# A change to a kernel

A Trainium2 kernel in Tile. Each change is traced through the code before it is run; then its result is given, and at the end why.

## The reference

~~~python
import numpy as np
import jax
import jax.numpy as jnp
def _softmax(x, axis=-1):
    return jax.nn.softmax(x, axis=axis)
def _gelu(x):
    return jax.nn.gelu(x, approximate=True)
def _silu(x):
    return jax.nn.silu(x)
def _sigmoid(x):
    return jax.nn.sigmoid(x)
def _layernorm(x, axis=-1, eps=1e-05):
    m = jnp.mean(x, axis=axis, keepdims=True)
    v = jnp.var(x, axis=axis, keepdims=True)
    return (x - m) / jnp.sqrt(v + eps)
def _scatter_add(tgt, idx, src, axis=0):
    return tgt.at[idx].add(src)
def _segment_sum(src, seg, n):
    return jax.ops.segment_sum(src, seg, n)
kernel_name = 'mk_prb_d1_jaxref_r8_bfec6f'
def setup_inputs(seed: int=0):
    np.random.seed(seed)
    _w = jnp.asarray
    def _L0_attn_setup():
        import jax, jax.numpy as jnp
        import numpy as np
        HEAD_NUM = 16
        NEG_BIG = 1000000.0
        key = jax.random.key(seed)
        ks = jax.random.split(key, 5)
        E = 128
        B, S = (1, 512)
        x = jax.random.normal(ks[0], (B, S, E), dtype=jnp.float32)
        W1 = jax.random.normal(ks[1], (E, 3 * E), dtype=jnp.float32) * (1.0 / np.sqrt(E))
        b1 = jax.random.normal(ks[2], (3 * E,), dtype=jnp.float32) * 0.02
        Wp = jax.random.normal(ks[3], (E, E), dtype=jnp.float32) * (1.0 / np.sqrt(E))
        bp = jax.random.normal(ks[4], (E,), dtype=jnp.float32) * 0.02
        return {'x': x, 'W1': W1, 'b1': b1, 'Wp': Wp, 'bp': bp}
    _L0_attn_in = _L0_attn_setup()
    def _L0_ffn_setup():
        import jax, jax.numpy as jnp
        import numpy as np
        TOP_K = 2
        def _ffn(x, gw, uw, dw):
            return jax.nn.silu(x @ gw.T) * (x @ uw.T) @ dw.T
        key = jax.random.key(seed)
        ks = jax.random.split(key, 8)
        w = lambda k, shape: jax.random.normal(k, shape, jnp.float32) * 0.02
        return dict(x=jax.random.normal(ks[0], (4, 256, 128), jnp.float32), gate_w=w(ks[1], (8, 128)), expert_gate=w(ks[2], (8, 352, 128)), expert_up=w(ks[3], (8, 352, 128)), expert_down=w(ks[4], (8, 128, 352)), shared_gate=w(ks[5], (352, 128)), shared_up=w(ks[6], (352, 128)), shared_down=w(ks[7], (128, 352)))
    _L0_ffn_in = _L0_ffn_setup()
    _d = {'L0_attn_x': _L0_attn_in['x'], 'L0_attn_W1': _L0_attn_in['W1'], 'L0_attn_b1': _L0_attn_in['b1'], 'L0_attn_Wp': _L0_attn_in['Wp'], 'L0_attn_bp': _L0_attn_in['bp'], 'L0_ffn_gate_w': _L0_ffn_in['gate_w'], 'L0_ffn_expert_gate': _L0_ffn_in['expert_gate'], 'L0_ffn_expert_up': _L0_ffn_in['expert_up'], 'L0_ffn_expert_down': _L0_ffn_in['expert_down'], 'L0_ffn_shared_gate': _L0_ffn_in['shared_gate'], 'L0_ffn_shared_up': _L0_ffn_in['shared_up'], 'L0_ffn_shared_down': _L0_ffn_in['shared_down']}
    _x0 = _d['L0_attn_x']
    _d['L0_attn_x'] = jax.random.normal(jax.random.fold_in(jax.random.key(seed), 1), (8, 512, 128), dtype=_x0.dtype)
    del _x0
    return _d
def reference(L0_attn_x, L0_attn_W1, L0_attn_b1, L0_attn_Wp, L0_attn_bp, L0_ffn_gate_w, L0_ffn_expert_gate, L0_ffn_expert_up, L0_ffn_expert_down, L0_ffn_shared_gate, L0_ffn_shared_up, L0_ffn_shared_down):
    def _L0_attn_ref(x, W1, b1, Wp, bp):
        import jax, jax.numpy as jnp
        import numpy as np
        HEAD_NUM = 16
        NEG_BIG = 1000000.0
        B, S, E = x.shape
        H = HEAD_NUM
        d = E // H
        dk = jnp.asarray(d, x.dtype) ** 0.5
        h = x @ W1 + b1
        h = jnp.swapaxes(h.reshape(B, S, H, 3 * d), 1, 2)
        q, k, v = (h[..., :d], h[..., d:2 * d], h[..., 2 * d:])
        w = jnp.einsum('bhqd,bhkd->bhqk', q, k) / dk
        mask = jnp.tril(jnp.ones((S, S), dtype=x.dtype))
        w = jax.nn.softmax(w * mask - (1.0 - mask) * NEG_BIG, axis=-1)
        a = jnp.einsum('bhqk,bhkd->bhqd', w, v)
        a = jnp.swapaxes(a, 1, 2).reshape(B, S, E)
        return a @ Wp + bp
    def _L0_ffn_ref(x, gate_w, expert_gate, expert_up, expert_down, shared_gate, shared_up, shared_down):
        import jax, jax.numpy as jnp
        import numpy as np
        TOP_K = 2
        def _ffn(x, gw, uw, dw):
            return jax.nn.silu(x @ gw.T) * (x @ uw.T) @ dw.T
        B, S, H = x.shape
        xf = x.reshape(-1, H)
        T = xf.shape[0]
        E = expert_gate.shape[0]
        shared = _ffn(xf, shared_gate, shared_up, shared_down)
        logits = xf @ gate_w.T
        probs = jax.nn.softmax(logits, axis=-1)
        topw, topi = jax.lax.top_k(probs, TOP_K)
        topw = topw / (topw.sum(-1, keepdims=True) + 1e-20)
        comb = jnp.zeros((T, E), xf.dtype).at[jnp.arange(T)[:, None], topi].add(topw)
        def body(acc, ws):
            gw, uw, dw, wcol = ws
            return (acc + _ffn(xf, gw, uw, dw) * wcol[:, None], None)
        routed, _ = jax.lax.scan(body, jnp.zeros_like(xf), (expert_gate, expert_up, expert_down, comb.T))
        return (shared + routed).reshape(B, S, H)
    x = L0_attn_x
    xn = _layernorm(x, axis=-1)
    x = x + _L0_attn_ref(xn, L0_attn_W1, L0_attn_b1, L0_attn_Wp, L0_attn_bp) + _L0_ffn_ref(xn, L0_ffn_gate_w, L0_ffn_expert_gate, L0_ffn_expert_up, L0_ffn_expert_down, L0_ffn_shared_gate, L0_ffn_shared_up, L0_ffn_shared_down)
    return x
_drawn_inputs = setup_inputs
def setup_inputs(seed=0):
    import zlib
    import numpy as np
    out = dict(_drawn_inputs(seed))
    spreads = {}
    factors = {'L0_attn_b1': 17.328,
     'L0_attn_bp': 15.961,
     'L0_ffn_gate_w': 8.0,
     'L0_ffn_expert_gate': 8.0,
     'L0_ffn_expert_up': 8.0,
     'L0_ffn_expert_down': 8.0,
     'L0_ffn_shared_gate': 5.959,
     'L0_ffn_shared_up': 5.908,
     'L0_ffn_shared_down': 5.937}
    for name, (base, spread) in spreads.items():
        noise = np.random.default_rng([zlib.crc32(name.encode()), seed]).standard_normal(out[name].shape)
        drawn = base * np.exp(spread * noise) if base else spread * noise
        out[name] = jnp.asarray(drawn.astype(out[name].dtype))
    for name, factor in factors.items():
        out[name] = (out[name] * factor).astype(out[name].dtype)
    return out
~~~

## The kernel

This version passes the check below. Lines that stand in the diff are not repeated here, as marked.

~~~python
import struct
from contextlib import ExitStack
from functools import partial
import concourse.bass as bass
import concourse.tile as tile
from concourse import mybir
from concourse.bass import ds, ts
from concourse.masks import make_identity
from concourse._compat import with_exitstack
F32 = mybir.dt.float32
I32 = mybir.dt.int32
BF16 = mybir.dt.bfloat16
AF = mybir.ActivationFunctionType
ALU = mybir.AluOpType
AX = mybir.AxisListType
PSUM = bass.MemoryType.PSUM
PE = mybir.EngineType.PE
DRAM = bass.MemoryType.DRAM
SYNC = mybir.DependencyInfo(mybir.DependencyClass.Sync, mybir.DependencyReason.DATA)
P = 128
B, S, E = 8, 512, 128
H, D = 16, 8
NC = S // P
NT = B * NC
NG = H // 4
HH = H // 2
# ... lines 27 to 42 stand in the diff
QK = 9 * D
@with_exitstack
def attn_moe_kernel(
    ctx: ExitStack,
    tc: tile.TileContext,
    x: bass.AP,
    w1q: bass.AP,
    w1k: bass.AP,
    bq: bass.AP,
    bk: bass.AP,
    w1v: bass.AP,
    bv: bass.AP,
    wp: bass.AP,
    bp: bass.AP,
    gate_w: bass.AP,
    w_exp: bass.AP,
    out: bass.AP,
):
    nc = tc.nc
    const = ctx.enter_context(tc.tile_pool(name="const", bufs=1))
    eps_sb = const.tile([P, 1], F32, name="eps_sb")
    nc.vector.memset(eps_sb, EPS)
    x_sb = const.tile([P, NT, E], F32, name="x_sb")
    w1q_sb = const.tile([E, P], F32, name="w1q_sb")
    w1k_sb = const.tile([E, P], F32, name="w1k_sb")
    bq_sb = const.tile([P, 1], F32, name="bq_sb")
    bk_sb = const.tile([P, 1], F32, name="bk_sb")
    w1v_sb = const.tile([E, H * D], F32, name="w1v_sb")
    bv_sb = const.tile([P, H, D], F32, name="bv_sb")
    gate_sb = const.tile([E, NE], F32, name="gate_sb")
    ws_sb = const.tile([P, 3 * FP], F32, name="ws_sb")
    wp_sb = const.tile([E, E], F32, name="wp_sb")
    bp_sb = const.tile([P, E], F32, name="bp_sb")
    def load_x(b):
        nc.sync.dma_start(x_sb[:, ts(b, NC), :], x[b].rearrange("(c p) e -> p c e", p=P))
    root = const.tile([P, 1], F32, name="root")
    nc.scalar.activation(root, eps_sb, AF.Sqrt)
    load_x(0)
    nc.sync.dma_start(w1q_sb, w1q)
    nc.sync.dma_start(w1k_sb, w1k)
    nc.scalar.dma_start(gate_sb, gate_w)
    nc.scalar.dma_start(bq_sb, bq)
    nc.scalar.dma_start(bk_sb, bk)
    nc.scalar.dma_start(w1v_sb, w1v)
    load_x(1)
    nc.sync.dma_start(bv_sb.rearrange("p h d -> p (h d)"), bv.to_broadcast([P, H * D]))
    for b in range(2, B):
        load_x(b)
    nc.sync.dma_start(ws_sb, w_exp[NE])
    ident = const.tile([P, P], F32, name="ident")
    make_identity(nc, ident)
    v_ext = []
    for i in range(NV):
        t = const.tile([P, NC, H, 32], F32, name=f"v_ext{i}")
        v_ext.append(t)
    qs, ks = [], []
    for i in range(NU):
        q = const.tile([P, HH, S], BF16, name=f"qs{i}")
        k = const.tile([P, HH, S], BF16, name=f"ks{i}")
        qs.append(q)
        ks.append(k)
    nc.gpsimd.memset(ks[0][64:96].rearrange("p h s -> p (h s)").bitcast(F32), PAIR_OF_ONES)
    for t in v_ext:
        nc.gpsimd.memset(t, 0.0)
        nc.gpsimd.memset(t[:, :, :, D : D + 1], 1.0)
    mask_q = const.tile([P, P], BF16, name="mask_q")
    mask_k = const.tile([P, P], BF16, name="mask_k")
    for m, sign in ((mask_q, 1), (mask_k, -1)):
        nc.gpsimd.memset(m, 0.0)
        nc.gpsimd.affine_select(
            out=m, in_=m, pattern=[[-sign, P]], compare_op=ALU.is_ge, fill=MASKED,
            base=0, channel_multiplier=sign,
        )
    ident16 = const.tile([P, P], BF16, name="ident16")
    nc.scalar.copy(ident16, ident)
    ones16 = const.tile([P, P], BF16, name="ones16")
    nc.gpsimd.memset(ones16, 1.0)
    before = const.tile([P, P], BF16, name="before")
    nc.gpsimd.affine_select(
        out=before, in_=ones16, pattern=[[1, P]], compare_op=ALU.is_gt, fill=0.0,
        base=0, channel_multiplier=-1,
    )
    count_i = const.tile([P, NB], I32, name="count_i")
    nc.gpsimd.iota(count_i, pattern=[[1, NB]], base=0, channel_multiplier=0)
    rank = const.tile([P, NE], F32, name="rank")
    for e in range(NE):
        nc.vector.memset(rank[:, e : e + 1], float(NE - e))
    upto = const.tile([P, NE, NE], F32, name="upto")
    nc.gpsimd.memset(upto, 1.0)
    nc.gpsimd.affine_select(
        out=upto, in_=upto, pattern=[[1, NE], [-1, NE]], compare_op=ALU.is_ge, fill=0.0,
        base=0, channel_multiplier=0,
    )
    xnT = const.tile([E, NT * P], F32, name="xnT")
    rows_attT = const.tile([P, NT * P], F32, name="rows_attT")
    rows = rows_attT.rearrange("p (t e) -> p t e", e=E)
    attT = rows_attT
    weight = const.tile([P, TOPK, NT], F32, name="weight")
    slot = const.tile([P, TOPK, NT], I32, name="slot")
    expert = const.tile([P, NB], I32, name="expert")
    dram1 = ctx.enter_context(tc.tile_pool(name="dram1", bufs=1, space=DRAM))
    slots = dram1.tile([NB * BLK, E], F32, name="slots")
    results = dram1.tile([NB * BLK, E], F32, name="results")
    def pool(name, bufs, **kw):
        return ctx.enter_context(tc.tile_pool(name=name, bufs=bufs, **kw))
    dram = pool("scratch", 2, space=DRAM)
    qk = pool("qk", 1)
    at = pool("at", 2)
    pr = pool("prob", 4)
    hid = pool("hid", 2)
    res = pool("res", 3)
    w_ps = pool("w_ps", 1, space=PSUM)
    m_ps = pool("m_ps", 1, space=PSUM)
    av_ps = pool("av_ps", 1, space=PSUM)
    gu_ps = pool("gu_ps", 1, space=PSUM)
    mi_ps = pool("mi_ps", 2, space=PSUM)
    def misc(shape, name, dtype=F32):
        return mi_ps.tile(shape, dtype, tag="mi", name=name)
    a_sb, in_dram, parts_of = {}, {}, {}
    def project_qk(b, i):
        if i == 0:
            p_new = qk.tile([P, 2, 3, S], BF16, name="parts")
            r_new = qk.tile([P, 2, S], F32, name="rest")
            parts_of[b] = p_new, r_new
        parts, rest = parts_of[b]
# ... lines 168 to 174 stand in the diff
        nc.scalar.copy(parts[:, i, 1, :], rest[:, i, :])
        nc.vector.tensor_tensor(parts[:, i, 2, :], rest[:, i, :], parts[:, i, 1, :], ALU.subtract)
        if i == 0:
            dq = dram.tile([3, D * H, S], BF16, name="dq")
            nc.sync.dma_start(dq.rearrange("p m s -> m p s"), parts[:, 0])
            in_dram[b] = (dq.rearrange("p (d h) s -> (p d) h s", h=H),)
        else:
            dk = dram.tile([5, D * H, S], BF16, name="dk")
# ... lines 183 to 188 stand in the diff
            nc.tensor.matmul(
                ps[:, c].rearrange("p h d -> p (h d)"),
                lhsT=xnT[:, ts(b * NC + c, P)], rhs=w1v_sb, start=True, stop=True,
            )
        nc.vector.tensor_tensor(
            v_ext[b % NV][:, :, :, :D], ps,
            bv_sb.unsqueeze(1).to_broadcast([P, NC, H, D]), ALU.add,
        )
    def fetch(u):
        b, half = divmod(u, 2)
        heads = ds(half * HH, HH)
        rows_q, rows_k = in_dram[b]
# ... lines 201 to 207 stand in the diff
        if queries:
            lhsT, rhs = q[:QK, ts(i, P)], k[:QK, : (i + 1) * P]
        else:
            lhsT, rhs = k[: QK + 3, ts(i, P)], q[: QK + 3, i * P :]
        nc.tensor.matmul(out_, lhsT=lhsT, rhs=rhs, start=True, stop=False)
    def masked(out_, m):
        nc.tensor.matmul(out_, lhsT=ident16, rhs=m, start=False, stop=True)
    TILES = [("wide", 0), ("wide", 2), ("mixed", 0), ("mixed", 2), ("half", 0)]
    NTILES = len(TILES)
    def fill(n, kind, j, queries):
        ps = (m_ps if queries else w_ps).tile([P, 2, S], F32, name="sc" if queries else "scT")
        m = mask_q if queries else mask_k
        by_width = {(i + 1) * P if queries else S - i * P: i for i in range(NC)}
        def diagonal(w):
            return w - P if queries else 0
        for t in range(2):
            if kind == "half":
                for u in range(2):
                    scores(ps[:, t, ts(u, 2 * P)], n, 2 * t + u, by_width[2 * P], queries)
                    at_ = u * 2 * P + diagonal(2 * P)
                    masked(ps[:, t, at_ : at_ + P], m)
                continue
            at_ = 0
            for w in (S,) if kind == "wide" else (3 * P, P):
                scores(ps[:, t, at_ : at_ + w], n, j + t, by_width[w], queries)
                d = at_ + diagonal(w)
                masked(ps[:, t, d : d + P], m)
                at_ += w
        return ps
    row_max = {}
    def maxima(n, kind, j):
        ps = fill(n, kind, j, True)
        if (kind, j) == TILES[0]:
            m_new = at.tile([P, 4, NC], F32, name="row_max")
            row_max[n] = m_new
        m = row_max[n]
        if kind == "wide":
            found = [(ps, m[:, j : j + 2, 3])]
        elif kind == "mixed":
            found = [
                (ps[:, :, : 3 * P], m[:, j : j + 2, 2]),
                (ps[:, :, 3 * P :], m[:, j : j + 2, 0]),
            ]
# ... lines 251 to 257 stand in the diff
        rest = at.tile([P, 16], F32, name="m_rest")
        nc.vector.scalar_tensor_tensor(parts[:, 0], m, -2.0, m, ALU.mult, ALU.add)
        nc.vector.scalar_tensor_tensor(rest, m, -1.0, parts[:, 0], ALU.mult, ALU.subtract)
        nc.vector.scalar_tensor_tensor(parts[:, 1], rest, 2.0, rest, ALU.mult, ALU.subtract)
        nc.vector.tensor_tensor(parts[:, 2], rest, parts[:, 1], ALU.subtract)
        return parts
    def shift(n, parts):
        ps = misc([48, P], "mT_ps", BF16)
        nc.tensor.transpose(ps, parts.rearrange("p r m -> p (r m)"), ident16)
        mT = at.tile([48, P], BF16, name="mT")
        nc.vector.tensor_copy(mT, ps)
        for r in range(3):
            nc.sync.dma_start(
                qs[n // 2 % NU][QK + r : QK + r + 1, ts(n % 2, 4), :].rearrange(
                    "o h (c s) -> o (h c) s", s=P
                ),
                mT[ts(r, 16)],
            )
    def weigh(n, kind, j):
        ps = fill(n, kind, j, False)
        pT = pr.tile([P, 2, S], F32, name="pT")
        nc.scalar.activation(pT, ps, AF.Exp, scale=D**-0.5)
        return pT
    def attend(n, tiles, av):
        b, g = divmod(n, NG)
        def add(jj, c, weights):
            nc.tensor.matmul(
                av[32 * jj : 32 * jj + 32, c * P :], lhsT=v_ext[b % NV][:, c, 4 * g + jj, :],
                rhs=weights, start=(c == 0), stop=(c == NC - 1), skip_group_check=True,
            )
        heads = [(j + t, pT[:, t]) for _, j, pT in reversed(tiles) for t in range(2)]
        kind = tiles[0][0]
        if kind == "wide":
            for jj, w in heads:
                add(jj, 0, w)
        elif kind == "mixed":
            for jj, w in heads:
                add(jj, 1, w[:, : 3 * P])
            for jj, w in heads:
                add(jj, 3, w[:, 3 * P :])
        else:
            for t, w in heads:
                for u in range(2):
                    add(2 * t + u, 2, w[:, ts(u, 2 * P)])
    group_sums = {}
    def evacuate(n, av):
        o_sb = at.tile([P, S], F32, name="o_sb")
        nc.scalar.copy(o_sb, av)
        group_sums[n] = o_sb
    def divide(n):
        b, g = divmod(n, NG)
        o_sb = group_sums.pop(n)
        ot = misc([P, NC, 4, 32], "ot")
        for c in range(NC):
            nc.tensor.transpose(ot[:, c].rearrange("p j s -> p (j s)"), o_sb[:, ts(c, P)], ident)
        rden = at.tile([P, NC, 4, 1], F32, name="rden")
        nc.vector.reciprocal(rden, ot[:, :, :, D : D + 1])
        if g == 0:
            a_new = at.tile([P, NC, E], F32, name="a_new")
            a_sb[b] = a_new
        nc.vector.tensor_tensor(
            a_sb[b][:, :, ts(g, 4 * D)].rearrange("p c (j d) -> p c j d", d=D),
            ot[:, :, :, :D], rden.to_broadcast([P, NC, 4, D]), ALU.mult,
        )
    def turn(b):
        ps = misc([E, S], "aT_ps")
        for c in range(NC):
            nc.tensor.transpose(ps[:, ts(c, P)], a_sb[b][:, c, :], ident)
        nc.scalar.copy(attT[:, ts(b, S)], ps)
    def offset(b):
        xb = x_sb[:, ts(b, NC), :]
        nc.gpsimd.tensor_tensor(xb, xb, bp_sb.unsqueeze(1).to_broadcast([P, NC, E]), ALU.add)
    def join(b):
        ps = misc([P, NC, E], "p_ps")
        for c in range(NC):
            nc.tensor.matmul(
                ps[:, c], lhsT=attT[:, ts(b * NC + c, P)], rhs=wp_sb, start=True, stop=True
            )
# ... lines 336 to 385 stand in the diff
        h = hidden.pop(k)
        y = misc([P, MB, E], "y")
# ... lines 388 to 414 stand in the diff
            slots, bass.IndirectOffsetOnAxis(ap=slot[:, i, t : t + 1], axis=0), rows[:, t, :], None,
        )
        if sent:
            tc.declare_no_dep(d.ins, group="sends", reason="no two pairs share a slot")
        tc.add_to_no_dep_group("sends", d.ins)
        sent.append(d.ins)
    got = {}
    def collect(t, i):
        r = later_pools["got"].tile([P, E], F32, name="r")
        nc.gpsimd.indirect_dma_start(
            r, None, results, bass.IndirectOffsetOnAxis(ap=slot[:, i, t : t + 1], axis=0)
# ... lines 426 to 477 stand in the diff
                nc.tensor.matmul(
# ... lines 479 to 500 stand in the diff
            return v.unsqueeze(2).to_broadcast([P, NT, NE])
        rank_b = rank.unsqueeze(1).to_broadcast([P, NT, NE])
        lmax = ro.tile([P, NT], F32, name="lmax")
        nc.vector.tensor_reduce(lmax, logits, AX.X, ALU.max)
        left = logits
        hots, tops = [], [lmax]
        for i in range(TOPK):
            if i:
                rest = ro.tile([P, NT, NE], F32, name="rest")
                nc.vector.scalar_tensor_tensor(rest, hots[0], MASKED, logits, ALU.mult, ALU.add)
                left = rest
                top = ro.tile([P, NT], F32, name=f"top{i}")
                nc.vector.tensor_reduce(top, left, AX.X, ALU.max)
                tops.append(top)
            cand = ro.tile([P, NT, NE], F32, name=f"cand{i}")
            nc.vector.tensor_tensor(cand, left, spread(tops[i]), ALU.is_equal)
            nc.vector.tensor_tensor(cand, cand, rank_b, ALU.mult)
            first = ro.tile([P, NT], F32, name=f"first{i}")
            nc.vector.tensor_reduce(first, cand, AX.X, ALU.max)
            hot = ro.tile([P, NT, NE], F32, name=f"hot{i}")
            nc.vector.tensor_tensor(hot, cand, spread(first), ALU.is_equal)
            hots.append(hot)
        both = ro.tile([P, NT, NE], BF16, name="both")
# ... lines 524 to 529 stand in the diff
            nc.tensor.matmul(
                place[:, t + 1 :], lhsT=ones16,
                rhs=both[:, t : t + 1].to_broadcast([P, NT - 1 - t, NE]),
                start=False, stop=False, skip_group_check=True,
            )
        nc.tensor.matmul(place, lhsT=before, rhs=both, start=False, stop=True)
        mine = ro.tile([P, NE], F32, name="mine")
        nc.vector.tensor_reduce(mine, both.rearrange("p t e -> p e t"), AX.X, ALU.add)
        mine16 = ro.tile([P, NE], BF16, name="mine16")
        nc.vector.tensor_copy(mine16, mine)
        total_ps = misc([P, NE], "total_ps")
        nc.tensor.matmul(total_ps, lhsT=ones16, rhs=mine16, start=True, stop=True)
        total = ro.tile([P, NE], F32, name="total")
        nc.vector.tensor_copy(total, total_ps)
        most = NT * P // BLK
        full_at = ro.tile([P, most], F32, name="full_at")
        nc.vector.tensor_scalar_mul(full_at, count[:, :most], float(BLK))
        over = ro.tile([P, NE, most], F32, name="over")
        nc.vector.tensor_tensor(
            over, total.unsqueeze(2).to_broadcast([P, NE, most]),
            full_at.unsqueeze(1).to_broadcast([P, NE, most]), ALU.is_gt,
        )
        blocks = ro.tile([P, NE], F32, name="blocks")
        nc.vector.tensor_reduce(blocks, over, AX.X, ALU.add)
        sums = ro.tile([P, NE, NE], F32, name="sums")
        nc.vector.tensor_tensor(
            sums, upto, blocks.unsqueeze(1).to_broadcast([P, NE, NE]), ALU.mult
        )
        ends = ro.tile([P, NE], F32, name="ends")
        nc.vector.tensor_reduce(ends, sums, AX.X, ALU.add)
        starts = ro.tile([P, NE], F32, name="starts")
        nc.vector.tensor_tensor(starts, ends, blocks, ALU.subtract)
        nc.vector.tensor_scalar_mul(starts, starts, float(BLK))
        where = ro.tile([P, NT, NE], F32, name="where")
        nc.vector.tensor_tensor(
            where, place, starts.unsqueeze(1).to_broadcast([P, NT, NE]), ALU.add
        )
        for i in range(TOPK):
            own = ro.tile([P, NT, NE], F32, name=f"own{i}")
            nc.vector.tensor_tensor(own, where, hots[i], ALU.mult)
            own_sum = ro.tile([P, NT], F32, name=f"own_sum{i}")
            nc.vector.tensor_reduce(own_sum, own, AX.X, ALU.add)
            nc.vector.tensor_copy(slot[:, i], own_sum)
        done = ro.tile([P, NB, NE], F32, name="done")
        nc.vector.tensor_tensor(
            done, count.unsqueeze(2).to_broadcast([P, NB, NE]),
            ends.unsqueeze(1).to_broadcast([P, NB, NE]), ALU.is_ge,
        )
        which = ro.tile([P, NB], F32, name="which")
        nc.vector.tensor_reduce(which, done, AX.X, ALU.add)
        nc.vector.tensor_scalar_min(expert, which, float(NE - 1))
        prob = ro.tile([P, NT, NE], F32, name="prob")
        nc.vector.tensor_tensor(prob, logits, spread(lmax), ALU.subtract)
        nc.scalar.activation(prob, prob, AF.Exp)
        psum = ro.tile([P, NT], F32, name="psum")
        nc.vector.tensor_reduce(psum, prob, AX.X, ALU.add)
        nc.vector.reciprocal(psum, psum)
        chosen = []
        for i in range(TOPK):
            p_ = ro.tile([P, NT], F32, name=f"p{i}")
            nc.vector.tensor_tensor(p_, tops[i], lmax, ALU.subtract)
            nc.scalar.activation(p_, p_, AF.Exp)
            nc.vector.tensor_tensor(p_, p_, psum, ALU.mult)
            chosen.append(p_)
        wsum = ro.tile([P, NT], F32, name="wsum")
        nc.vector.tensor_tensor(wsum, chosen[0], chosen[1], ALU.add)
        nc.vector.tensor_scalar_add(wsum, wsum, 1e-20)
        nc.vector.reciprocal(wsum, wsum)
        for i in range(TOPK):
# ... lines 599 to 639 stand in the diff
        if g == 0 and b + 1 < B:
            due(5 * n + 3, partial(project_qk, b + 1, 0))
            due(5 * n + 4, partial(project_qk, b + 1, 1))
            due(5 * n + 5, partial(project_v, b + 1))
        if g == 2:
            due(5 * n + 2, partial(offset, b))
        for i, (kind, j) in enumerate(TILES):
            step = n * NTILES + i
# ... lines 648 to 655 stand in the diff
            late = []
            if i == 1:
                av = av_ps.tile([P, S], F32, name="av")
            if i in (1, 3, 4):
# ... lines 660 to 670 stand in the diff
            due(step + 3, partial(turn, b))
            due(step + 4, partial(join, b))
    for f in late:
        f()
    while aside or beside is not None:
        do, more = next(beside, (None, []))
        if do is None and not more and not aside:
            break
        if do is not None:
            do()
        aside.extend(more)
        while aside:
            aside.pop(0)()
    for step in sorted(ready):
        for f in ready[step]:
            f()
    while gathers:
        collect(*gathers[0])
        add_up(*gathers.pop(0))
    for b in range(B):
        nc.sync.dma_start(out[b].rearrange("(c p) e -> p c e", p=P), x_sb[:, ts(b, NC), :])
_OUT = (B, S, E)
def _lay_out(inp):
    import numpy as np
    a = {k: np.asarray(v) for k, v in inp.items()}
    w1 = a["L0_attn_W1"].reshape(E, H, 3 * D)
    b1 = a["L0_attn_b1"].reshape(H, 3 * D)
    def by_dim(v):
        return np.swapaxes(v, -1, -2).reshape(*v.shape[:-2], D * H)
    def experts(name):
        return np.concatenate([a[f"L0_ffn_expert_{name}"], a[f"L0_ffn_shared_{name}"][None]], axis=0)
    pad = ((0, 0), (0, 0), (0, FP - FF))
    w_gate = np.pad(experts("gate").transpose(0, 2, 1), pad)
    w_up = np.pad(experts("up").transpose(0, 2, 1), pad)
    w_down = np.pad(experts("down"), pad)
    w_down = w_down.reshape(NE + 1, E, NF, P).transpose(0, 3, 2, 1).reshape(NE + 1, P, FP)
    arrays = {
        "x": a["L0_attn_x"],
        "w1q": by_dim(w1[:, :, :D]),
        "w1k": by_dim(w1[:, :, D : 2 * D]),
        "bq": by_dim(b1[:, :D]).reshape(P, 1),
        "bk": by_dim(b1[:, D : 2 * D]).reshape(P, 1),
        "w1v": w1[:, :, 2 * D :].reshape(E, H * D),
        "bv": b1[:, 2 * D :].reshape(1, H * D),
        "wp": a["L0_attn_Wp"],
        "bp": a["L0_attn_bp"].reshape(1, E),
        "gate_w": a["L0_ffn_gate_w"].T,
        "w_exp": np.concatenate([w_gate, w_up, w_down], axis=2),
    }
    return {f"in_{k}_dram": np.ascontiguousarray(v) for k, v in arrays.items()}
def kernel(**inputs):
    import concourse.bacc as bacc
    from concourse.bass_utils import run_bass_kernel_spmd
    nc = bacc.Bacc("TRN2", target_bir_lowering=False, num_devices=1)
    arrays = _lay_out(inputs)
    args = [
        nc.dram_tensor(k, v.shape, mybir.dt.from_np(v.dtype), kind="ExternalInput").ap()
        for k, v in arrays.items()
    ]
    args.append(nc.dram_tensor("out_0_dram", _OUT, F32, kind="ExternalOutput").ap())
    with tile.TileContext(nc) as tc:
        attn_moe_kernel(tc, *args)
    r = run_bass_kernel_spmd(nc, [arrays], core_ids=[0])
    return r.results[0]["out_0_dram"]
~~~

## The check

Each version is built for the chip and then run in the instruction-level simulator with its race detector on. The run must end, and the outputs must be finite and agree with the reference within bounds. A version can fail by a data race, a semaphore race, a deadlock, NaN or inf, wrong values, a read of memory that it has not written, or a refusal by the build. The simulator fills memory that was never written with NaN and refuses most reads of bytes that still belong to an earlier tile. Tile gives a tile its slot at its first write; tiles of one tag take their slots in the order in which the code first writes them, while other ready work may be reordered; a deadlock over slots is found when the kernel is built.

## Change 1, to the kernel above

~~~diff
--- before.py
+++ after.py
@@ -27,16 +27,18 @@
 NU = 3
 NV = 2
 AHEAD = 8
-EARLY = 10
+EARLY = 11
 NE = 8
 FF = 352
 NF = 3
 FP = NF * P
 TOPK = 2
 NP = TOPK * NT * P
+BLK = P
 MB = 2
-BLK = MB * P
-NB = NP // BLK + NE - 1
+PAIR = MB * BLK
+NB = (NP // BLK + NE - 1 + MB - 1) // MB * MB
+LAG = 4
 EPS = 1e-5
 MASKED = -1e30
 PAIR_OF_ONES = struct.unpack("<f", b"\x80\x3f\x80\x3f")[0]
@@ -168,7 +170,7 @@
         w, bias = ((w1q_sb, bq_sb), (w1k_sb, bk_sb))[i]
         ps = misc([P, S], "qk_ps")
         nc.tensor.matmul(ps, lhsT=w, rhs=xnT[:, ts(b, S)], start=True, stop=True)
-        nc.scalar.activation(parts[:, i, 0, :], ps, AF.Identity, bias=bias)
+        first = nc.scalar.activation(parts[:, i, 0, :], ps, AF.Identity, bias=bias).ins
         nc.vector.scalar_tensor_tensor(
             rest[:, i, :], ps, bias, parts[:, i, 0, :], ALU.add, ALU.subtract
         )
@@ -183,6 +185,7 @@
             nc.sync.dma_start(dk[:3].rearrange("p m s -> m p s"), parts[:, 1])
             nc.sync.dma_start(dk[3:].rearrange("p m s -> m p s"), parts[:, 1, :2])
             in_dram[b] += (dk.rearrange("p (d h) s -> (p d) h s", h=H),)
+        return first
     def project_v(b):
         ps = misc([P, NC, H, D], "v_ps")
         for c in range(NC):
@@ -201,7 +204,8 @@
         for r in range(3):
             at_ = slice(24 * r, 24 * r + 24)
             nc.sync.dma_start(qs[u % NU][at_], rows_q[:, heads])
-            nc.sync.dma_start(ks[u % NU][at_], rows_k[8 * r : 8 * r + 24, heads])
+            d = nc.sync.dma_start(ks[u % NU][at_], rows_k[8 * r : 8 * r + 24, heads])
+        return d.ins
     def scores(out_, n, jj, i, queries):
         u, h = n // 2 % NU, n % 2 * 4 + jj
         q, k = qs[u][:, h, :], ks[u][:, h, :]
@@ -251,7 +255,7 @@
         else:
             found = [(ps.rearrange("p t (u k) -> p (t u) k", u=2), m[:, :, 1])]
         for x_, out_ in found:
-            nc.vector.tensor_reduce(out_, x_, AX.X, ALU.max)
+            last["vector"] = nc.vector.tensor_reduce(out_, x_, AX.X, ALU.max).ins
     def shift_parts(n):
         m = row_max.pop(n).rearrange("p j c -> p (j c)")
         parts = at.tile([P, 3, 16], BF16, name="m_parts")
@@ -336,50 +340,59 @@
         xb = x_sb[:, ts(b, NC), :]
         nc.vector.tensor_tensor(xb, ps, xb, ALU.add)
     stream = [("shared", j) for j in range(EARLY)]
-    stream += [("routed", j) for j in range(NB)]
+    stream += [("routed", j) for j in range(NB // MB)]
     stream += [("shared", j) for j in range(EARLY, NT // MB)]
-    held, turned, hidden = {}, {}, {}
+    weights, held, turned, hidden = {}, {}, {}, {}
     later_pools = {}
     sent, stored = [], []
-    def load(k):
-        kind, j = stream[k]
-        if kind == "shared":
+    last = {}
+    def load_weights(k, c):
+        if k >= len(stream) or stream[k][0] == "shared":
             return
+        j = MB * stream[k][1] + c
         e = nc.sync.value_load(expert[0:1, j : j + 1], min_val=0, max_val=NE - 1)
         w = later_pools["wexp"].tile([P, 3 * FP], F32, name="w")
         nc.sync.dma_start(w, w_exp[ds(e, 1)].rearrange("o p f -> p (o f)"))
+        weights.setdefault(k, []).append(w)
+    def load_slots(k):
+        if k >= len(stream) or stream[k][0] == "shared":
+            return
+        j = stream[k][1]
         s = later_pools["inp"].tile([P, MB, E], F32, name="s")
-        d = nc.sync.dma_start(s, slots[ts(j, BLK)].rearrange("(c p) e -> p c e", p=P))
+        d = nc.sync.dma_start(s, slots[ts(j, PAIR)].rearrange("(c p) e -> p c e", p=P))
         for i in sent:
             tc.add_manual_dep(d.ins, i.name, SYNC, reason="any pair may be in this block")
-        held[k] = w, s
+        held[k] = s
     def turn_slots(k):
         kind, j = stream[k]
         if kind == "shared":
-            turned[k] = ws_sb, xnT[:, ts(j, BLK)]
+            turned[k] = [ws_sb], xnT[:, ts(j, PAIR)]
             return
-        w, s = held.pop(k)
-        ps = misc([E, BLK], "s_ps")
+        s = held.pop(k)
+        ps = misc([E, PAIR], "s_ps")
         for c in range(MB):
             nc.tensor.transpose(ps[:, ts(c, P)], s[:, c, :], ident)
-        sT = later_pools["inp"].tile([E, BLK], F32, name="sT")
+        sT = later_pools["inp"].tile([E, PAIR], F32, name="sT")
         nc.scalar.copy(sT, ps)
-        turned[k] = w, sT
+        turned[k] = weights.pop(k), sT
     def chunk(k, f):
         w, sT = turned[k]
         if f == 0:
-            h_new = hid.tile([P, NF, BLK], F32, name="h")
+            h_new = hid.tile([P, NF, PAIR], F32, name="h")
             hidden[k] = h_new
         h = hidden[k]
-        gu = gu_ps.tile([P, 2, BLK], F32, name="gu")
+        gu = gu_ps.tile([P, 2, PAIR], F32, name="gu")
         for i in range(2):
-            nc.tensor.matmul(
-                gu[:, i], lhsT=w[:, ds(i * FP + f * P, P)], rhs=sT, start=True, stop=True
-            )
-        th = res.tile([P, BLK], F32, name="th")
+            for c in range(len(w)):
+                part = ts(c, PAIR // len(w))
+                nc.tensor.matmul(
+                    gu[:, i, part], lhsT=w[c][:, ds(i * FP + f * P, P)], rhs=sT[:, part],
+                    start=True, stop=True,
+                )
+        th = res.tile([P, PAIR], F32, name="th")
         nc.scalar.activation(th, gu[:, 0], AF.Tanh, scale=0.5)
         nc.vector.scalar_tensor_tensor(th, th, 1.0, gu[:, 0], ALU.add, ALU.mult)
-        nc.vector.tensor_tensor(h[:, f], gu[:, 1], th, ALU.mult)
+        last["vector"] = nc.vector.tensor_tensor(h[:, f], gu[:, 1], th, ALU.mult).ins
     def down(k):
         kind, j = stream[k]
         w, _ = turned.pop(k)
@@ -388,27 +401,27 @@
         for c in range(MB):
             for f in range(NF):
                 nc.tensor.matmul(
-                    y[:, c], lhsT=h[:, f, ts(c, P)], rhs=w[:, ds(2 * FP + f * P, P)],
+                    y[:, c], lhsT=h[:, f, ts(c, P)],
+                    rhs=w[c % len(w)][:, ds(2 * FP + f * P, P)],
                     start=(f == 0), stop=(f == NF - 1),
                 )
         if kind == "routed":
             o = res.tile([P, MB, E], F32, name="o")
             nc.scalar.copy(o, y)
-            nc.sync.dma_start(results[ts(j, BLK)].rearrange("(c p) e -> p c e", p=P), o)
+            nc.sync.dma_start(results[ts(j, PAIR)].rearrange("(c p) e -> p c e", p=P), o)
             stored.append(j)
             return
         xb = x_sb[:, ts(j, MB), :]
         nc.vector.scalar_tensor_tensor(xb, y, 0.5, xb, ALU.mult, ALU.add)
     def experts():
-        load(0)
-        load(1)
         turn_slots(0)
         for k in range(len(stream)):
             yield partial(chunk, k, 0), [partial(down, k - 1)] if k else []
             yield partial(chunk, k, 1), [partial(turn_slots, k + 1)] if k + 1 < len(stream) else []
+            load_weights(k + 1, 1)
+            load_weights(k + 2, 0)
+            load_slots(k + 2)
             yield partial(chunk, k, 2), []
-            if k + 2 < len(stream):
-                load(k + 2)
         yield None, [partial(down, len(stream) - 1)]
     def send(i, t):
         d = nc.gpsimd.indirect_dma_start(
@@ -426,52 +439,85 @@
         )
         got[t, i] = r
     def add_up(t, i):
-        nc.vector.scalar_tensor_tensor(
-            x_sb[:, t, :], got.pop((t, i)), weight[:, i, t : t + 1], x_sb[:, t, :],
-            ALU.mult, ALU.add,
-        )
+        with tc.issue_after(last["vector"]):
+            nc.vector.scalar_tensor_tensor(
+                x_sb[:, t, :], got.pop((t, i)), weight[:, i, t : t + 1], x_sb[:, t, :],
+                ALU.mult, ALU.add,
+            )
     order = ctx.enter_context(tc.manual_schedule(engines={PE}))
+    beside = experts()
+    aside = []
+    late = []
+    total_steps = B * NG * NTILES
+    ready = {}
+    def due(step, f):
+        ready.setdefault(step, []).append(f)
+    def look(t):
+        n, i = divmod(t, NTILES)
+        maxima(n, *TILES[i])
+        if i == NTILES - 1:
+            parts = shift_parts(n)
+            due(t - AHEAD + 1, partial(shift, n, parts))
+    def side(step, most):
+        for f in ready.pop(step, []):
+            f()
+        for _ in range(most):
+            if aside:
+                aside.pop(0)()
+    def extra():
+        do, more = next(beside, (None, []))
+        if do is not None:
+            do()
+        aside.extend(more)
+    def ahead(t):
+        look(t)
+        extra()
+        side(t - AHEAD, 1)
     with tc.tile_pool(name="ln", bufs=3) as ln, tc.tile_pool(name="router", bufs=1) as ro:
         count = ro.tile([P, NB], F32, name="count")
-        nc.scalar.copy(count, count_i)
+        nc.gpsimd.tensor_copy(count, count_i)
         logits = ro.tile([P, NT, NE], F32, name="logits")
         zeros = ro.tile([P, 1, E], F32, name="zeros")
         nc.gpsimd.memset(zeros, 0.0)
-        def clear():
-            step = 10
-            for at_ in range(0, NB * MB, step):
-                n = min(step, NB * MB - at_)
-                nc.sync.dma_start(
-                    slots[at_ * P : (at_ + n) * P].rearrange("(c p) e -> p c e", p=P),
-                    zeros.to_broadcast([P, n, E]),
+        mv = ro.tile([P, NT, 2], F32, name="mv")
+        rstd = ro.tile([P, NT], F32, name="rstd")
+        less = ro.tile([P, NT], F32, name="less")
+        def clear(behind):
+            step = 12
+            for at_ in range(0, NB, step):
+                d = nc.gpsimd.dma_start(
+                    slots[at_ * P : (at_ + step) * P].rearrange("(c p) e -> p c e", p=P),
+                    zeros.to_broadcast([P, step, E]),
                 )
+                tc.add_manual_dep(d.ins, behind.name, SYNC, reason="the queues are theirs till then")
+        def scale(b0, b1):
+            for t in range(b0 * NC, b1 * NC):
+                stats = ln.tile([P, 6], F32, name="stats")
+                nc.vector.bn_stats(stats, x_sb[:, t, :])
+                nc.vector.bn_aggr(mv[:, t, :], stats)
+            these = slice(b0 * NC, b1 * NC)
+            std = ln.tile([P, (b1 - b0) * NC], F32, name=f"std{b0}", bufs=1)
+            nc.scalar.activation(std, mv[:, these, 1], AF.Sqrt, bias=eps_sb)
+            nc.vector.reciprocal(rstd[:, these], std)
+            nc.vector.scalar_tensor_tensor(
+                less[:, these], mv[:, these, 0], -1.0, rstd[:, these], ALU.mult, ALU.mult
+            )
         def norm(b):
-            mv = ro.tile([P, NC, 2], F32, name=f"mv{b}")
-            for c in range(NC):
-                stats = ln.tile([P, 6], F32, name="stats")
-                nc.vector.bn_stats(stats, x_sb[:, b * NC + c, :])
-                nc.vector.bn_aggr(mv[:, c, :], stats)
-            std = ln.tile([P, NC], F32, name="std")
-            nc.scalar.activation(std, mv[:, :, 1], AF.Sqrt, bias=eps_sb)
-            rstd = ln.tile([P, NC], F32, name="rstd")
-            nc.vector.reciprocal(rstd, std)
-            less = ln.tile([P, NC], F32, name="less")
-            nc.vector.scalar_tensor_tensor(less, mv[:, :, 0], -1.0, rstd, ALU.mult, ALU.mult)
             tp = misc([E, S], "tp")
             for c in range(NC):
                 t = b * NC + c
                 if c % 2:
                     nc.scalar.activation(
                         rows[:, t, :], x_sb[:, t, :], AF.Identity,
-                        bias=less[:, c : c + 1], scale=rstd[:, c : c + 1],
+                        bias=less[:, t : t + 1], scale=rstd[:, t : t + 1],
                     )
                 else:
                     nc.vector.scalar_tensor_tensor(
-                        rows[:, t, :], x_sb[:, t, :], rstd[:, c : c + 1],
-                        less[:, c : c + 1].to_broadcast([P, E]), ALU.mult, ALU.add,
+                        rows[:, t, :], x_sb[:, t, :], rstd[:, t : t + 1],
+                        less[:, t : t + 1].to_broadcast([P, E]), ALU.mult, ALU.add,
                     )
                 nc.tensor.transpose(tp[:, ts(c, P)], rows[:, t, :], ident)
-            nc.scalar.copy(xnT[:, ts(b, S)], tp)
+            return nc.scalar.copy(xnT[:, ts(b, S)], tp).ins
         def gate(b):
             lg = misc([P, NC, NE], "lg")
             for c in range(NC):
@@ -479,22 +525,30 @@
                     lg[:, c, :], lhsT=xnT[:, ts(b * NC + c, P)], rhs=gate_sb, start=True, stop=True
                 )
             nc.scalar.copy(logits[:, ts(b, NC), :], lg)
-        norm(0)
+        scale(0, 1)
+        first = norm(0)
         project_qk(0, 0)
-        project_qk(0, 1)
-        fetch(0)
-        norm(1)
+        first_k = project_qk(0, 1)
+        behind = fetch(0)
         project_v(0)
         gate(0)
         for i in range(1, NU):
             nc.sync.dma_start(ks[i][QK : QK + 3], ks[0][QK : QK + 3])
         fetch(1)
-        for b in range(2, B):
+        clear(behind)
+        with tc.issue_after(first):
+            scale(1, 3)
+        scale(3, B)
+        with tc.issue_after(first_k):
+            norm(1)
+        gate(1)
+        for b in range(2, 4):
             norm(b)
-            gate(b - 1)
-            if b == 2:
-                clear()
-        gate(B - 1)
+            gate(b)
+        for b in range(4, B):
+            ahead(b - 4)
+            norm(b)
+            gate(b)
         nc.sync.dma_start(wp_sb, wp)
         nc.sync.dma_start(bp_sb, bp.to_broadcast([P, E]))
         def spread(v):
@@ -524,6 +578,8 @@
         nc.vector.tensor_tensor(both, hots[0], hots[1], ALU.add)
         none = ro.tile([P, NT, NE], BF16, name="none")
         nc.vector.memset(none, 0.0)
+        for t in range(B - 4, B - 2):
+            ahead(t)
         place = misc([P, NT, NE], "place")
         nc.tensor.matmul(place, lhsT=before, rhs=none, start=True, stop=False)
         for t in range(NT - 1):
@@ -599,41 +655,17 @@
             nc.vector.scalar_tensor_tensor(
                 weight[:, i], chosen[i], 0.5, wsum, ALU.mult, ALU.mult
             )
-    later_pools["wexp"] = pool("wexp", 3)
+    later_pools["wexp"] = pool("wexp", 5)
     later_pools["inp"] = pool("inp", 3)
     later_pools["got"] = pool("got", 16)
     for i in range(TOPK):
         for t in range(NT):
             send(i, t)
-    beside = experts()
-    aside = []
-    late = []
-    total = B * NG * NTILES
+    for t in range(B - 2, AHEAD):
+        ahead(t)
     gathers = [(t, i) for t in range(NT) for i in range(TOPK)]
-    ready = {}
-    def due(step, f):
-        ready.setdefault(step, []).append(f)
-    def look(t):
-        n, i = divmod(t, NTILES)
-        maxima(n, *TILES[i])
-        if i == NTILES - 1:
-            parts = shift_parts(n)
-            due(t - AHEAD + 1, partial(shift, n, parts))
-    def side(step, most):
-        for f in ready.pop(step, []):
-            f()
-        for _ in range(most):
-            if aside:
-                aside.pop(0)()
-    def extra():
-        do, more = next(beside, (None, []))
-        if do is not None:
-            do()
-        aside.extend(more)
-    for t in range(AHEAD):
-        look(t)
-        extra()
-        side(t - AHEAD, 1)
+    spare = total_steps + AHEAD - NF * len(stream)
+    alone = {total_steps - 2 - 2 * i for i in range(spare)}
     for n in range(B * NG):
         b, g = divmod(n, NG)
         waiting = []
@@ -648,8 +680,9 @@
             if i == 3 and n % 2 == 1 and (n + 3) // 2 < 2 * B:
                 fetch((n + 3) // 2)
             waiting.append((kind, j, weigh(n, kind, j)))
-            extra()
-            if step + AHEAD < total:
+            if step not in alone:
+                extra()
+            if step + AHEAD < total_steps:
                 look(step + AHEAD)
             for f in late:
                 f()
@@ -660,11 +693,11 @@
                 late = [partial(attend, n, waiting, av)]
                 waiting = []
             side(step, 1)
-            if len(stored) == NB:
-                for _ in range(3):
+            if len(stored) == NB // MB:
+                for _ in range(2 + step % 2):
                     if gathers:
                         collect(*gathers[0])
-                        due(step + 4, partial(add_up, *gathers.pop(0)))
+                        due(step + LAG, partial(add_up, *gathers.pop(0)))
         late.append(partial(evacuate, n, av))
         due(step + 2, partial(divide, n))
         if g == NG - 1:
~~~

### Trace

1. The diff in order.
 - Constants: EARLY 11, BLK 128, PAIR 256, NB rounded to even, LAG 4.
 - `project_qk` returns its Identity activation's instruction. `fetch` returns its last DMA.
 - `maxima` and `chunk` record `last["vector"]`.
 - The stream has NB // MB routed entries. `load` splits into `load_weights` (tag w) and `load_slots` (tag s). `turned` holds a list of weight tiles; `chunk` and `down` index it.
 - `add_up` goes inside `issue_after`. `look`, `side`, `extra` and `due` move up, and `ahead` is new.
 - `clear` moves to gpsimd with a manual dependency. `scale` is split out of `norm`, with mv, rstd and less covering all 32 tiles.
 - Norm, gate and ahead are interleaved.
 - wexp goes from 3 to 5 buffers. `alone` skips some extras. The gather rate changes.

2. Block counts. NP = 2·32·128 = 8192 and NB = (64+8-1+1)//2·2 = 72, so `slots` and `results` have 9216 rows. `most` = 4096/128 = 32, enough because a token picks an expert once. The sum of eight ceilings is at most 64+7 = 71 blocks, under 72. `count[:, :most]` stays inside 72 columns. Block 71 gets `which` = 8, clamped to 7, a legal index for `w_exp`. The routed pairs write 36·256 = 9216 rows of `results`, and `clear` covers 6·12·128 = 9216 rows with no tail. All indices fit.

3. Does the stream index weights properly? It is 11 + 36 + 5 = 52 entries. At k=9, before the third yield: `load_weights(10,1)` returns (shared), `load_weights(11,0)` loads block 0, `load_slots(11)` loads pair 0. At k=10: (11,1) is block 1, then (12,0) is block 2. Each list is therefore [c=0, c=1], matching `w[c % len(w)]` and `part=ts(c, 128)`. At k=45: (46,1) is block 71, and entry 47 is shared and returns. `turn_slots(k+1)` comes with the second yield, after s was loaded one entry earlier, but it pops `weights` before anything: for k+1=11 it runs at k=10's second step, when only c=0 is listed. `weights.pop(11)` would then remove the list before c=1 is appended.

4. That needs exact timing. `yield partial(chunk, 10, 1), [partial(turn_slots, 11)]` is consumed by `extra()`, which extends `aside`. Then `side(step, 1)` pops it in that same step, if nothing is queued before it. The generator resumes only at the next `extra()`, in the next step, and only then executes `load_weights(11, 1)`. So `turn_slots(11)` has already run `weights.pop(k)`, taking a list of length 1. The later `weights.setdefault(11, []).append(w)` makes a new list that nobody pops for entry 11.

5. Could a backlog in `aside` delay `turn_slots` past the load? Two items enter per three steps and one leaves per step. In the loop, down(9) enters at chunk(10,0) and leaves through that step's `side`. turn_slots(11) enters at chunk(10,1) and leaves in that step. Extra index 31 falls at step 31-8 = 23, where `side(23, 1)` runs all ready functions and then pops one aside item. In the ahead phase, too, every extra is followed by `side(t - AHEAD, 1)`, so no backlog carries over. `side(step, 1)` stands in the step loop unconditionally as printed, after `look` and `late`. Hence the pop precedes the append.

6. Does the popped list have another reference through which c=1 arrives? `turned[k] = weights.pop(k), sT` keeps the same list object, but `setdefault` finds no key 11 and creates a fresh list. So `turned[11][0]` is the one tile for block 0. Then `chunk(11, f)` has `len(w)` = 1, `part = ts(0, 256)`, and all 256 rows go through block 0's expert; `down` uses `w[c % 1]`, the same tile.

7. What follows for entry 12? `load_weights(12,0)` at k=10 creates weights[12] = [block 2]. turn_slots(12) at k=11's second step pops it with one tile; block 3 arrives later in an orphan list. The same repeats through k=46. Every odd block is multiplied with its even neighbour's expert. No Python error arises, since every pop finds its key and shapes agree.

8. Are the numbers affected? Odd blocks whose expert equals the even block's come out right. Expert boundaries fall wherever the block counts put them: with about 8 blocks per expert and seven boundaries, a pair is mixed when a running total `ends` is odd. Should all seven be even, results would agree. With drawn counts near 1024 rows, each ceiling is about 8 or 9 or more widely spread, so an odd running total is very likely. A mixed pair sends up to 128 rows through a wrong expert, with weights scaled by 8, which is a large error in those tokens.

9. Do the orphan tiles cause a hang or an unread-tile fault first? Tile w with 5 buffers is first written in the order (11,0), (11,1), (12,0), (12,1), (13,0), (13,1). An orphan has only its DMA as accessor, so its release follows that DMA. (13,1) can take the slot of the orphan (11,1), free after its DMA; the slot of (11,0) is free after down(11), which is emitted at chunk(12,0). No cycle; no unwritten byte is read.

10. Space, in bytes per partition. Const 125,696; qk 10,240; at 9,280; prob 16,384; hid 6,144; res 6,144: 173,888. wexp 23,040, inp 6,144, got 8,192 bring 211,264. The Trainium skill's SBUF page gives 224 − 16, about 208 KiB, so about 1,600 remain. PSUM stays at 2+2+1+1+2 = 8 banks.

11. Remaining places. `clear` on gpsimd waits for fetch(0)'s last DMA, which needs only earlier gpsimd memsets: no cycle. down(0) in ahead(3) writes x_sb tiles 0 and 1 after their norm. `spare` = 160+8−156 = 12, so extras total 156. `stored` reaches 36 near step 133; in the order of the code at most 10 of 16 got tiles are alive. The four matmuls into one gu bank are each complete groups, so clearing bits harms no sum.

12. Forecast: build, ordering and space appear to hold, while routed odd blocks use the wrong expert's weights whenever a pair straddles an expert boundary. Finite but wrong outputs are expected; only all-even boundaries would hide it.

Verdict before the run: it gives wrong values (chance of passing: 6 in 100).

### Result

The version gave wrong values.

~~~text
output 0 (8, 512, 128): relative error 2.970e-01 (under 2e-2 is asked for); farthest at (0, 5, 122): 12.576578140258789 for -21.850608825683594
~~~

## Trying a fix

Steps 4 to 7 found this fault: `weights.pop(k)` runs before the block c=1 tile is appended, so odd blocks use their neighbour's expert. The message's relative error 2.970e-01 and 12.58 for -21.85 at (0, 5, 122) fit. The repair must leave the list in `weights`, so that the append reaches `turned`.

~~~diff
--- before.py
+++ after.py
@@ -375,5 +375,5 @@
         sT = later_pools["inp"].tile([E, PAIR], F32, name="sT")
         nc.scalar.copy(sT, ps)
-        turned[k] = weights.pop(k), sT
+        turned[k] = weights[k], sT
     def chunk(k, f):
         w, sT = turned[k]
~~~

`turned[k]` now shares the list that `load_weights(k, 1)` extends before `chunk(k, 0)`, so `len(w)` is 2 for routed entries. The second tile now lives until `down(k)`. At most five w tiles are then held; the next two follow `down(k - 2)` relative to their own entry, which frees two slots. No space is added. A fault elsewhere hidden behind the large error remains the smaller risk. Chance of passing: 92 in 100.

The patched version passed the check.

The run confirms that keeping the list in `weights` is enough to pass; the patched version was not run on a chip. The patch cures the fault and gives up nothing of the change. Emitting `load_weights(k + 1, 1)` before the second yield would mend it too, untried. The forecast's "the next two follow `down(k - 2)` relative to their own entry" is false for the c=0 tile: entry 14's follows `down(11)`, not `down(12)`.

## Why change 1 failed

The rule comes from the code: `pop` removes the key, and a later `setdefault` makes a new list, so a consumer may pop only when the last part has been appended. Before the change, `load(k)` stored `w, s` together in one step, so `turn_slots` could not find half an entry.

A chip would give wrong values too, because the built program itself multiplies by the wrong weights.

The trace in hindsight. The forecast was right, for the real cause. Step 4 decided it, and steps 5 to 7 carried it through. Step 3's "Each list is therefore [c=0, c=1]" is false: the popped list holds c=0 alone, as the end of that step and step 4 say. Its "it pops `weights` before anything" is also false as worded: `turn_slots` pops `held`, emits the transposes and the copy into `sT`, and pops `weights` in its last line, though still before the c=1 append.

Step 11's "The four matmuls into one gu bank" is false for the version that was run: with one tile in `w` there are two matmuls per `gu`. In the patched version there are four for routed entries. Its "needs only earlier gpsimd memsets" is false: fetch(0)'s last DMA also reads `dk`, which `project_qk(0, 1)` fills, but that too is emitted before `clear`, so the absence of a cycle stands.

The totals 211,264 bytes, 156 extras and step 133 recount correctly. The result settles step 8's doubt, since not all boundaries were even. The pass of the patched version supports step 10 on space, and shows that five slots suffice also when both tiles of a pair are read.

To carry over. When a change splits a load into parts that a generator emits around a yield, check that the consumer queued by that yield does not pop the container before the later part is appended, since a Python-side orphan raises no error.
